# Scalar-engine issue order in the steady-state trip body: expert activations and the hidden-layer normalisation path

A Trainium2 kernel in raw Bass, reviewed for correctness before it was run.

## The reference

~~~python
import numpy as np
import jax
import jax.numpy as jnp
def _softmax(x, axis=-1):
    return jax.nn.softmax(x, axis=axis)
def _gelu(x):
    return jax.nn.gelu(x, approximate=True)
def _silu(x):
    return jax.nn.silu(x)
def _sigmoid(x):
    return jax.nn.sigmoid(x)
def _layernorm(x, axis=-1, eps=1e-05):
    m = jnp.mean(x, axis=axis, keepdims=True)
    v = jnp.var(x, axis=axis, keepdims=True)
    return (x - m) / jnp.sqrt(v + eps)
def _scatter_add(tgt, idx, src, axis=0):
    return tgt.at[idx].add(src)
def _segment_sum(src, seg, n):
    return jax.ops.segment_sum(src, seg, n)
kernel_name = 'mk_adj_ffn_d1_adj_r2_58db5b'
def setup_inputs(seed: int=0):
    np.random.seed(seed)
    _w = jnp.asarray
    def _rec_inputs():
        import jax
        import jax.numpy as jnp
        _gk = jax.random.key(seed)
        x = 7.22e-05 + 1 * jax.random.normal(jax.random.fold_in(_gk, 1), (16, 512, 256), jnp.float32)
        _w = (1.0 + jnp.arange(512, dtype=jnp.float32)) ** (-0.5)
        _w = _w / _w.mean()
        _pij = jnp.clip(0.00390625 * _w[:, None] * _w[None, :], 0.0, 1.0)
        _a = jax.random.uniform(jax.random.fold_in(_gk, 2), (16, 512, 512)) < _pij
        _a = jnp.logical_or(_a, jnp.swapaxes(_a, -1, -2))
        _a = jnp.logical_or(_a, jnp.eye(512, dtype=bool))
        _af = _a.astype(jnp.float32)
        _af = _af * jax.random.uniform(jax.random.fold_in(_gk, 3), (16, 512, 512), jnp.float32, 0.05, 1)
        adj = _af
        return (x, adj)
    x, adj = _rec_inputs()
    def _L0_gnn_setup():
        import jax, jax.numpy as jnp
        import numpy as np
        EPS_LN = 1e-05
        def hypergraph_conv(x, adj, W, b):
            N, C, _ = adj.shape
            H = (adj != 0).astype(x.dtype)
            w = adj.reshape(N, -1)[:, :C]
            xw = jnp.einsum('ncd,hd->nch', x, W)
            Dn = jnp.einsum('nce,ne->nc', H, w)
            Dn = jnp.where(Dn > 0, 1.0 / Dn, 0.0)
            Be = H.sum(axis=1)
            Be = jnp.where(Be > 0, 1.0 / Be, 0.0)
            m = Be[:, :, None] * jnp.einsum('nce,nch->neh', H, xw)
            out = Dn[:, :, None] * jnp.einsum('nce,neh->nch', H, m)
            return out + b
        def layer_norm(x, g, b):
            mu = jnp.mean(x, axis=-1, keepdims=True)
            var = jnp.var(x, axis=-1, keepdims=True)
            return (x - mu) * jax.lax.rsqrt(var + EPS_LN) * g + b
        key = jax.random.key(seed)
        ks = jax.random.split(key, 4)
        N, C, Din, Dh, Dout = (16, 512, 256, 512, 256)
        x = jax.random.normal(ks[0], (N, C, Din), dtype=jnp.float32)
        adj = jax.random.uniform(ks[1], (N, C, C), dtype=jnp.float32, minval=0.1, maxval=1.0)
        W1 = jax.random.normal(ks[2], (Dh, Din), dtype=jnp.float32) * (1.0 / np.sqrt(Din))
        b1 = jnp.zeros((Dh,), dtype=jnp.float32)
        gamma = jnp.ones((Dh,), dtype=jnp.float32)
        beta = jnp.zeros((Dh,), dtype=jnp.float32)
        W2 = jax.random.normal(ks[3], (Dout, Dh), dtype=jnp.float32) * (1.0 / np.sqrt(Dh))
        b2 = jnp.zeros((Dout,), dtype=jnp.float32)
        return {'x': x, 'adj': adj, 'W1': W1, 'b1': b1, 'gamma': gamma, 'beta': beta, 'W2': W2, 'b2': b2}
    _L0_gnn_all = _L0_gnn_setup()
    _L0_gnn_in = {k: v for k, v in _L0_gnn_all.items() if k in ('W1', 'b1', 'gamma', 'beta', 'W2', 'b2')}
    del _L0_gnn_all
    def _L0_ffn_setup():
        import jax, jax.numpy as jnp
        import numpy as np
        B, S, DIM, E, K = (8, 4096, 256, 4, 2)
        EPS = 1e-06
        key = jax.random.key(seed)
        ks = jax.random.split(key, 4)
        scale = 0.02
        return {'x': jax.random.normal(ks[0], (B, S, DIM), dtype=jnp.float32), 'router_w': jax.random.normal(ks[1], (DIM, E), dtype=jnp.float32) * scale, 'router_b': jnp.zeros((E,), jnp.float32), 'expert_w': jax.random.normal(ks[2], (E, DIM, DIM), dtype=jnp.float32) * scale, 'expert_b': jnp.zeros((E, DIM), jnp.float32), 'out_w': jax.random.normal(ks[3], (DIM, DIM), dtype=jnp.float32) * scale, 'out_b': jnp.zeros((DIM,), jnp.float32), 'norm_w': jnp.ones((DIM,), jnp.float32)}
    _L0_ffn_all = _L0_ffn_setup()
    _L0_ffn_in = {k: v for k, v in _L0_ffn_all.items() if k in ('router_w', 'router_b', 'expert_w', 'expert_b', 'out_w', 'out_b', 'norm_w')}
    del _L0_ffn_all
    return {'x': x, 'adj': adj, 'L0_gnn_W1': _L0_gnn_in['W1'], 'L0_gnn_b1': _L0_gnn_in['b1'], 'L0_gnn_gamma': _L0_gnn_in['gamma'], 'L0_gnn_beta': _L0_gnn_in['beta'], 'L0_gnn_W2': _L0_gnn_in['W2'], 'L0_gnn_b2': _L0_gnn_in['b2'], 'L0_ffn_router_w': _L0_ffn_in['router_w'], 'L0_ffn_router_b': _L0_ffn_in['router_b'], 'L0_ffn_expert_w': _L0_ffn_in['expert_w'], 'L0_ffn_expert_b': _L0_ffn_in['expert_b'], 'L0_ffn_out_w': _L0_ffn_in['out_w'], 'L0_ffn_out_b': _L0_ffn_in['out_b'], 'L0_ffn_norm_w': _L0_ffn_in['norm_w']}
def reference(x, adj, L0_gnn_W1, L0_gnn_b1, L0_gnn_gamma, L0_gnn_beta, L0_gnn_W2, L0_gnn_b2, L0_ffn_router_w, L0_ffn_router_b, L0_ffn_expert_w, L0_ffn_expert_b, L0_ffn_out_w, L0_ffn_out_b, L0_ffn_norm_w):
    import jax
    import jax.numpy as jnp
    def _L0_gnn_ref(x, adj, W1, b1, gamma, beta, W2, b2):
        import jax, jax.numpy as jnp
        import numpy as np
        EPS_LN = 1e-05
        def hypergraph_conv(x, adj, W, b):
            N, C, _ = adj.shape
            H = (adj != 0).astype(x.dtype)
            w = adj.reshape(N, -1)[:, :C]
            xw = jnp.einsum('ncd,hd->nch', x, W)
            Dn = jnp.einsum('nce,ne->nc', H, w)
            Dn = jnp.where(Dn > 0, 1.0 / Dn, 0.0)
            Be = H.sum(axis=1)
            Be = jnp.where(Be > 0, 1.0 / Be, 0.0)
            m = Be[:, :, None] * jnp.einsum('nce,nch->neh', H, xw)
            out = Dn[:, :, None] * jnp.einsum('nce,neh->nch', H, m)
            return out + b
        def layer_norm(x, g, b):
            mu = jnp.mean(x, axis=-1, keepdims=True)
            var = jnp.var(x, axis=-1, keepdims=True)
            return (x - mu) * jax.lax.rsqrt(var + EPS_LN) * g + b
        h = jax.nn.relu(hypergraph_conv(x, adj, W1, b1))
        h = layer_norm(h, gamma, beta)
        y = hypergraph_conv(h, adj, W2, b2)
        return y + x
    def _L0_ffn_ref(x, router_w, router_b, expert_w, expert_b, out_w, out_b, norm_w):
        import jax, jax.numpy as jnp
        import numpy as np
        B, S, DIM, E, K = (8, 4096, 256, 4, 2)
        EPS = 1e-06
        b, s, d = x.shape
        logits = x @ router_w + router_b
        topw, topi = jax.lax.top_k(logits, K)
        topw = jax.nn.softmax(topw, axis=-1)
        t = b * s
        xf = x.reshape(t, d)
        idx = topi.reshape(t, K)
        w = topw.reshape(t, K).astype(x.dtype)
        mask = jnp.zeros((t, E), x.dtype).at[jnp.arange(t)[:, None], idx].set(w)
        h = jax.nn.silu(jnp.einsum('td,edh->teh', xf, expert_w) + expert_b)
        comb = jnp.einsum('te,teh->th', mask, h)
        out = comb @ out_w + out_b
        y = xf + out
        rms = jnp.sqrt(jnp.mean(y * y, axis=-1, keepdims=True) + EPS)
        return (norm_w * (y / rms)).reshape(b, s, d)
    x = x + _L0_gnn_ref(_layernorm(x, axis=-1), adj, L0_gnn_W1, L0_gnn_b1, L0_gnn_gamma, L0_gnn_beta, L0_gnn_W2, L0_gnn_b2)
    x = x + _L0_ffn_ref(_layernorm(x, axis=-1), L0_ffn_router_w, L0_ffn_router_b, L0_ffn_expert_w, L0_ffn_expert_b, L0_ffn_out_w, L0_ffn_out_b, L0_ffn_norm_w)
    return x
_drawn_inputs = setup_inputs
def setup_inputs(seed=0):
    import zlib
    import numpy as np
    out = dict(_drawn_inputs(seed))
    spreads = {'L0_gnn_b1': (0.0, 0.1),
     'L0_gnn_gamma': (1.0, 0.2),
     'L0_gnn_beta': (0.0, 0.1),
     'L0_gnn_b2': (0.0, 0.474),
     'L0_ffn_router_b': (0.0, 2.0),
     'L0_ffn_expert_b': (0.0, 0.8),
     'L0_ffn_out_b': (0.0, 1.81),
     'L0_ffn_norm_w': (1.0, 0.6)}
    factors = {'L0_ffn_router_w': 8.0, 'L0_ffn_expert_w': 8.0, 'L0_ffn_out_w': 8.0}
    for name, (base, spread) in spreads.items():
        noise = np.random.default_rng([zlib.crc32(name.encode()), seed]).standard_normal(out[name].shape)
        drawn = base * np.exp(spread * noise) if base else spread * noise
        out[name] = jnp.asarray(drawn.astype(out[name].dtype))
    for name, factor in factors.items():
        out[name] = (out[name] * factor).astype(out[name].dtype)
    return out
~~~

## The kernel before

This version passed the check below.

Parts that the change does not touch are left out, as marked.

~~~python
from contextlib import ExitStack
import concourse.bass as bass
from concourse import mybir
ALU = mybir.AluOpType
ACT = mybir.ActivationFunctionType
F32 = mybir.dt.float32
F16 = mybir.dt.float16
BF16 = mybir.dt.bfloat16
I32 = mybir.dt.int32
X = mybir.AxisListType.X
P = 128
EPS_LN = 1e-5
EPS_RMS = 1e-6
XS = 2.0 ** 11
A2S = 2.0 ** -9
HS = 2.0 ** 10
WS = 2.0 ** 13
VS = 2.0 ** -19
def build(nc, x, adj, adjt, wrow, w1t, b1, gamma, beta, w2t, b2, rw, rb, ew, eb, ow, ob, nw, out):
    N, C, D = x.shape[0], adj.shape[1], x.shape[3]
    DH = w1t.shape[1]
    NE = ew.shape[1]
    CT, KD, KH = C // P, D // P, DH // P
    CG = 2
    assert (C, D, DH, NE) == (512, 256, 512, 4)
    with ExitStack() as ctx:
        def sb(name, shape, dt):
            return ctx.enter_context(nc.sbuf_tensor(name, shape, dt))
        def sem(name):
            return ctx.enter_context(nc.semaphore(name))
        bank = [ctx.enter_context(nc.psum_tensor(f"bank{i}", [P, 512], F32)) for i in range(8)]
        A1_BANK, D_BANK, A2_BANK, DEG_BANK = (0, 3), 2, (4, 1), 7
        DEG = slice(64, 64 + CT)
        A3_BANK, HNT_BANK, V_BANK, U_BANK, B3_BANK = (0, 3, 4, 1), (2, 0, 2, 0), (1, 2), (3, 4), (1, 2)
        XT_BANK, R_BANK, E_BANK, O_BANK = (5, 6), 7, (5, 6, 7, 5, 6, 7, 5, 6), (6, 7)
        MT_BANK, MB_BANK = 2, (3, 4, 3, 4)
# ... lines 37 to 162 left out
        LAST = N - 1
        def last_silu(e):
            return (silu if e < 2 else r)[:, 2 * (e % 2):2 * (e % 2) + 2, :]
        T_E, T_XT, T_R, T_MB, T_O, T_ROW = (1, 2, 5), (5, 0), (3, 4), ((6, 7), (0, 3)), (6, 7, 4, 5), CG * P
# ... lines 167 to 230 left out
        def _(gp):
# ... lines 232 to 264 left out
            ALL = slice(0, CT)
# ... lines 266 to 272 left out
                gp.wait_ge(wp_dn, 3)
                tt(wr2[:, :, :], wr1[:, :, :], wparts[:, :, :, 1], ALU.subtract).then_inc(wp_dn, 1)
                gp.wait_ge(wp_dn, 4)
                nc.gpsimd.tensor_copy(wparts[:, :, :, 2], wr2[:, :, :]).then_inc(wp_dn, 1)
                gp.wait_ge(wp_dn, 5)
            def prep_x(g, again=True):
                if again:
                    gp.wait_ge(d_rdy, g)
                root(xstat, xmv, xve, xrs, xnm, xnb, xrs_st, g, 4, 0, ALL, 1, 1)
                if not again:
                    split_w()
                nc.gpsimd.tensor_copy(wcur[:, :, :], wparts[:, g, :, :]).then_inc(w_cur, 1)
            def add_x(g):
                gp.wait_ge(xn_kept, 16 * g + 16)
                gp.dma_start(xb[:, :, :], x[g], accum_op=ALU.add).then_inc(xb_x, 16)
            def add_b2(g):
                gp.wait_ge(xb_x, 16 * g + 16)
                tt(spare_p[:, :], mone[:, 0:1], mone[:, 0:1], ALU.mult)
                gp.dma_start(xb[:, :, :], b2, accum_op=ALU.add).then_inc(xb_dn, 16)
            def add_x2(f):
                gp.wait_ge(x2_dn, 4 * f + 4)
                gp.wait_ge(x2o_set, 16 * f + 16)
                tt(spare_p[:, :], mone[:, 0:1], mone[:, 0:1], ALU.mult)
                gp.dma_start(x2o[:, :, :], x2[:, :, :], accum_op=ALU.add).then_inc(x2o_dn, 16)
            def roots_y(f, s, k):
                gp.wait_ge(sq_dn, 4 * f + s.stop)
                tt(yme[:, s], yms[:, s], epsrms[:, s], ALU.add).then_inc(rr_st, 1)
                gp.wait_ge(rr_st, 2 * f + k + 1)
                tt(yrr[:, s], yme[:, s], mhalf[:, s], ALU.pow).then_inc(rr_st, 1)
            def add_yf(q, j):
                s = slice(CG * j, CG * j + CG)
                gp.wait_ge(yf_dn, 4 * q + CG * j + CG)
                if j == 0:
                    gp.wait_ge(x1_st, 16 * q + 16)
                gp.dma_start(out[q][:, s, :], yf[:, s, :], accum_op=ALU.add).then_inc(out_st, 16)
            prep_x(0, again=False)
            def body(gp, g, conv, ffn, late, prep):
                f, q = g - 1, g - 2
                if late:
                    for j in range(2):
                        add_yf(q, j)
                if prep and ffn:
                    prep_x(g + 1)
                if ffn:
                    add_x2(f)
                if conv and ffn:
                    add_x(g)
                if conv:
                    for t in range(CT):
                        root(hstat, hmv, hve, hrs, hnm, hnb, hrs_st, g, 16, 4 * t, slice(t, t + 1), 4, t + 1)
                    if not ffn:
                        add_x(g)
                        prep_x(g + 1)
                    add_b2(g)
                if ffn and prep:
                    roots_y(f, ALL, 0)
                if conv:
                    for j in range(2):
                        root(ystat, ymv, yve, yrs, ynm, ynb, yrs_st, g, 8, 4 * j, slice(CG * j, CG * j + CG), 2, j + 1)
            def tail(gp):
                gp.wait_ge(x2_dn, 4 * LAST + 4)
                gp.wait_ge(last_ob, 16)
                tt(spare_p[:, :], mone[:, 0:1], mone[:, 0:1], ALU.mult)
                gp.dma_start(xin[:, :, :], x2[:, :, :], accum_op=ALU.add).then_inc(x2o_dn, 16)
                roots_y(LAST - 1, ALL, 0)
                s = slice(0, T_ROW)
                for e in range(1, NE):
                    gp.wait_ge(comb_st, 7 * LAST + e + 1)
                    if e > 1:
                        gp.wait_ge(last_sum, e - 1)
                    tt(comb[:, :, s], comb[:, :, s], last_silu(e)[:, :, s], ALU.add).then_inc(last_sum, 1)
                for j in range(2):
                    add_yf(LAST - 1, j)
                for j in range(2):
                    roots_y(LAST, slice(CG * j, CG * j + CG), 2 * j)
            steps(gp, body, tail)
        @block.scalar
        def _(act):
            af = nc.scalar.activation
            def prep_x(g, tiles, again=True):
                if tiles[0] == 0:
                    act.wait_ge(xrs_st, 4 * g + 4)
                    if again:
                        act.wait_ge(xn_kept, 16 * g)
                        act.wait_ge(xs_lo, g)
                for t in tiles:
                    af(xn[:, t, :], xin[:, t, :], ACT.Identity, bias=xnb[:, t:t + 1],
                       scale=xrs[:, t:t + 1]).then_inc(xn_dn, 1)
            def prep_x_hi(g, again=True):
                act.wait_ge(xn_dn, 4 * g + 4)
                if again:
                    act.wait_ge(a1_rdy, 2 * g)
                af(xsh[:, :, :], xn[:, :, :], ACT.Copy, scale=XS).then_inc(xs_hi, 1)
            act.wait_ge(tables, 1)
            af(ysq[:, 0:1], epsln[:, 0:1], ACT.Silu).then_inc(table_set, 1)
            def flat3(t):
                return t[:, :, :].rearrange("p k n -> p (k n)")
            def setup_abs_a():
                act.wait_ge(a_in, 32)
                af(absbuf[:, 0, :], flat3(w1f), ACT.Abs).then_inc(a_abs, 1)
            def setup_abs_b():
                act.wait_ge(b_in, 48)
                for k in range(KH):
                    af(w2g[:, k, :], w2f[:, k, :], ACT.Copy, scale=gam[:, k:k + 1]).then_inc(b_abs, 1)
            def setup_abs_b2():
                act.wait_ge(b_abs, KH)
                af(absbuf[:, 1, :], flat3(w2g), ACT.Abs).then_inc(b_abs, 1)
            setup_abs_b()
            prep_x(0, range(CT), again=False)
            prep_x_hi(0, again=False)
            setup_abs_a()
            setup_abs_b2()
            def setup_abs_ew():
                act.wait_ge(c_in, 16 * 6)
                af(silu[:, :, :].rearrange("p k n -> p (k n)"), flat3(ewf), ACT.Abs).then_inc(c_abs, 1)
            def setup_abs_c():
                af(x2[:, 0:2, :], owf[:, :, :], ACT.Abs).then_inc(c_abs, 1)
                af(x2[:, 2, 0:KD * NE], flat3(rwf), ACT.Abs).then_inc(c_abs, 1)
            def setup_hi(s_scale, parts, s_hi):
                act.wait_ge(s_scale, 1)
                for full, hi, col in parts:
                    af(hi[:, :, :], full[:, :, :], ACT.Copy, scale=wsc[:, col:col + 1]).then_inc(s_hi, 1)
            def expert(act, f, i):
                act.wait_ge(e_rdy, 8 * f + i + 1)
                if i >= 4:
                    act.wait_ge(comb_st, 7 * f + (1 if i < 6 else 3))
                af(silu[:, i % 4, :], bank[E_BANK[i]][:, :], ACT.Silu, bias=ebcol[:, i:i + 1],
                   scale=ksc[:, 2:3]).then_inc(silu_dn, 1)
            def mask_copy(act, f):
                act.wait_ge(mt_rdy, f + 1)
                af(mt16[:, :], bank[MT_BANK][:, 0:256].bitcast(F16), ACT.Copy).then_inc(mt_cp, 1)
            def relu(act, g, t):
                act.wait_ge(z_dn, 4 * g + t + 1)
                af(r[:, t, :], z[:, t, :], ACT.Relu).then_inc(relu_dn, 1)
            def norm_h(act, g, t):
                act.wait_ge(hrs_st, 16 * g + 4 * t + 4)
                af(hn[:, t, :], r[:, t, :], ACT.Identity, bias=hnb[:, t:t + 1],
                   scale=hrs[:, t:t + 1]).then_inc(hn_dn, 1)
            def hnt_part(act, g, t):
                act.wait_ge(hnt_rdy, 4 * g + t + 1)
                af(hnth[:, t, :], bank[HNT_BANK[t]][:, :], ACT.Copy, scale=HS).then_inc(hnt_hi, 1)
            def v_part(act, g, j):
                act.wait_ge(v_rdy, 2 * g + j + 1)
                af(vh[:, CG * j:CG * j + CG, :], bank[V_BANK[j]][:, :].rearrange("p (t d) -> p t d", t=CG),
                   ACT.Copy, scale=VS).then_inc(v_hi, 1)
            def ct_part(act, f, j):
                act.wait_ge(comb_st, 7 * f + 7)
                s = slice(256 * j, 256 * j + 256)
                af(cth[:, :, s], comb[:, :, s], ACT.Copy, scale=ksc[:, 5:6]).then_inc(ct_hi, 1)
            def squares(act, f, j):
                act.wait_ge(y_dn, 2 * f + j + 1)
                for t in range(CG * j, CG * j + CG):
                    if t > 0:
                        act.wait_ge(sq_dn, 4 * f + t)
                    af(ysq[:, :], y[:, t, :], ACT.Square, scale=D ** -0.5, accum_out=yms[:, t:t + 1]).then_inc(sq_dn, 1)
            def a1_part(act, g, j):
                act.wait_ge(be_dn, g + 1)
                act.wait_ge(a1_rdy, 2 * g + j + 1)
                for e in range(CG * j, CG * j + CG):
                    af(a1h[:, e, :], bank[A1_BANK[j]][:, D * (e % CG):D * (e % CG) + D], ACT.Copy,
                       scale=be[:, e:e + 1]).then_inc(a1_hi, 1)
            def x2_part(act, f, j):
                act.wait_ge(yrs_st, 8 * f + 4 * j + 4)
                for t in range(CG * j, CG * j + CG):
                    af(x2[:, t, :], x1[:, t, :], ACT.Identity, bias=ynb[:, t:t + 1],
                       scale=yrs[:, t:t + 1]).then_inc(x2_dn, 1)
            def body(act, g, conv, ffn, late, prep):
                f = g - 1
                if conv:
                    a1_part(act, g, 0)
                if ffn:
                    x2_part(act, f, 0)
                if conv:
                    a1_part(act, g, 1)
                if conv and not ffn:
                    setup_hi(a_scale, ((w1f, w1h, W1),), a_hi)
                if ffn:
                    x2_part(act, f, 1)
                if conv and ffn and not late:
                    setup_hi(c_scale, ((ewf, ewh, EX),), c_hi)
                if ffn:
                    for j in range(2):
                        act.wait_ge(xt_rdy, 2 * f + j + 1)
                        af(xth[:, :, 256 * j:256 * j + 256],
                           bank[XT_BANK[j]][:, :].rearrange("p (k c) -> p k c", k=KD),
                           ACT.Copy, scale=XS).then_inc(xt_hi, 1)
                if conv:
                    for k in range(KD):
                        act.wait_ge(a2_rdy, 2 * g + k + 1)
                        af(a2h[:, k, :], bank[A2_BANK[k]][:, :], ACT.Copy, scale=A2S).then_inc(a2_hi, 1)
                    if not ffn:
                        setup_abs_ew()
                        setup_hi(b_scale, ((w2g, w2h, W2),), b_hi)
                if ffn:
                    expert(act, f, 0)
                if prep and ffn:
                    prep_x(g + 1, (0, 1))
                if ffn:
                    act.wait_ge(arg_dn, f + 1)
                    af(th[:, :, :], arg[:, :, :], ACT.Tanh).then_inc(th_dn, 1)
                if prep and ffn:
                    prep_x(g + 1, (2, 3))
                if conv:
                    relu(act, g, 0)
                    relu(act, g, 1)
                if ffn:
                    expert(act, f, 1)
                if prep and ffn:
                    prep_x_hi(g + 1)
                if ffn:
                    mask_copy(act, f)
                if conv:
                    relu(act, g, 2)
                    if not ffn:
                        norm_h(act, g, 0)
                if ffn:
                    expert(act, f, 2)
                if conv:
                    if ffn:
                        norm_h(act, g, 0)
                    relu(act, g, 3)
                if ffn:
                    expert(act, f, 3)
                if conv:
                    norm_h(act, g, 1)
                if ffn:
                    expert(act, f, 4)
                if conv:
                    if not ffn:
                        hnt_part(act, g, 0)
                    norm_h(act, g, 2)
                    if not ffn:
                        setup_abs_c()
                if ffn:
                    expert(act, f, 5)
                if conv:
                    if ffn:
                        hnt_part(act, g, 0)
                    else:
                        hnt_part(act, g, 1)
                    norm_h(act, g, 3)
                if conv:
                    if ffn:
                        hnt_part(act, g, 1)
                if ffn:
                    expert(act, f, 6)
                    expert(act, f, 7)
                if conv:
                    hnt_part(act, g, 2)
                    hnt_part(act, g, 3)
                    v_part(act, g, 0)
                if ffn:
                    ct_part(act, f, 0)
                    ct_part(act, f, 1)
                if conv:
                    v_part(act, g, 1)
                if conv:
                    for e in range(CT):
                        if e % CG == 0:
                            act.wait_ge(u_rdy, 2 * g + e // CG + 1)
                        af(uh[:, e, :], bank[U_BANK[e // CG]][:, D * (e % CG):D * (e % CG) + D], ACT.Copy,
                           scale=be[:, e:e + 1]).then_inc(u_hi, 1)
                if conv and not ffn:
                    prep_x(g + 1, range(CT))
                    prep_x_hi(g + 1)
                    setup_hi(c_scale, ((rwf, rwh, RW), (owf, owh, OW)), c_hi)
                if ffn and prep:
                    squares(act, f, 0)
                    squares(act, f, 1)
            def last_experts(act, h, e):
                c = slice(T_ROW * h, T_ROW * h + T_ROW)
                act.wait_ge(e_rdy, 8 * LAST + 4 * h + e + 1)
                for m in range(2):
                    i = 2 * e + m
                    b = bank[T_E[(4 * h + e) % 3]][:, T_ROW * m:T_ROW * m + T_ROW]
                    af(last_silu(e)[:, m, c], b, ACT.Silu, bias=ebcol[:, i:i + 1], scale=ksc[:, 2:3]).then_inc(silu_dn, 1)
            def last_xt(act, h):
                act.wait_ge(xt_rdy, 2 * LAST + h + 1)
                af(xth[:, :, T_ROW * h:T_ROW * h + T_ROW],
                   bank[T_XT[h]][:, :].rearrange("p (k c) -> p k c", k=KD), ACT.Copy, scale=XS).then_inc(xt_hi, 1)
            def last_tanh(act, h):
                s = slice(CG * h, CG * h + CG)
                act.wait_ge(arg_dn, LAST + h + 1)
                af(th[:, s, :], arg[:, s, :], ACT.Tanh).then_inc(th_dn, 1)
            def last_mask(act, h):
                act.wait_ge(mt_rdy, LAST + h + 1)
                af(mt16[:, T_ROW * h:T_ROW * h + T_ROW], bank[T_R[h]][:, 0:P].bitcast(F16), ACT.Copy).then_inc(mt_cp, 1)
            def last_ct(act, h):
                if h == 0:
                    act.wait_ge(last_sum, 3)
                else:
                    act.wait_ge(comb_st, 7 * LAST + 11)
                c = slice(T_ROW * h, T_ROW * h + T_ROW)
                af(cth[:, :, c], comb[:, :, c], ACT.Copy, scale=ksc[:, 5:6]).then_inc(ct_hi, 1)
            def tail(act):
                x2_part(act, LAST, 0)
                last_xt(act, 0)
                x2_part(act, LAST, 1)
                squares(act, LAST - 1, 0)
                squares(act, LAST - 1, 1)
                last_tanh(act, 0)
                last_xt(act, 1)
                last_experts(act, 0, 0)
                last_experts(act, 0, 1)
                last_mask(act, 0)
                last_tanh(act, 1)
                last_experts(act, 0, 2)
                last_experts(act, 0, 3)
                last_mask(act, 1)
                last_experts(act, 1, 0)
                last_experts(act, 1, 1)
                last_ct(act, 0)
                last_experts(act, 1, 2)
                last_experts(act, 1, 3)
                last_ct(act, 1)
                for t in range(CT):
                    act.wait_ge(last_y, t + 1)
                    act.wait_ge(sq_dn, 4 * LAST + t)
                    af(ysq[:, :], y[:, t, :], ACT.Square, scale=D ** -0.5, accum_out=yms[:, t:t + 1]).then_inc(sq_dn, 1)
            steps(act, body, tail)
        @block.vector
        def _(dve):
            v = nc.vector
            TT, TS, STT = v.tensor_tensor, v.tensor_scalar, v.scalar_tensor_tensor
            count = [0]
            def done(ins):
                count[0] += 1
                ins.then_inc(own, 1)
                dve.wait_ge(own, count[0])
            def flat(t):
                return t.rearrange("p t e j -> p (t e j)")
            def prep_h(g, again=True):
                dve.wait_ge(adj_in, 16 * g + 16)
                if again:
                    dve.wait_ge(u_rdy, 2 * g)
                TS(h16[:, :, :], adjin[:, :, :], 0.0, None, ALU.not_equal).then_inc(h_made, 1)
            def prep_ht(g):
                dve.wait_ge(adjt_in, 16 * g + 16)
                TS(ht16[:, :, :], adjtin[:, :, :], 0.0, None, ALU.not_equal).then_inc(ht_made, 1)
            def prep_x_stats(g):
                dve.wait_ge(x_in, 16 * g + 16)
                for t in range(CT):
                    v.bn_stats(xbn[:, t, :], xin[:, t, :]).then_inc(xbn_dn, 1)
            def prep_x_aggr(g, again=True):
                dve.wait_ge(xbn_dn, 4 * g + 4)
                if again:
                    dve.wait_ge(xrs_st, 4 * g)
                v.memset(spare[:, :], 0.0)
                for t in range(CT):
                    ins = v.bn_aggr(xmv[:, t, :], xbn[:, t, :])
                ins.then_inc(xstat, 1)
            def prep_x_lo(g):
                dve.wait_ge(xs_hi, g + 1)
                STT(xsl[:, :, :], xn[:, :, :], XS, xsh[:, :, :], ALU.mult, ALU.subtract).then_inc(xs_lo, 1)
            prep_x_stats(0)
            prep_x_aggr(0, again=False)
            def setup_scales(cols, paired):
                c0 = cols.start
                if paired:
                    done(TT(pmax[:, c0:c0 + 1], pmax[:, c0:c0 + 1], pmax[:, c0 + 1:c0 + 2], ALU.max))
                done(TS(pmax[:, cols], pmax[:, cols], 1e-30, 1e30, ALU.max, ALU.min))
                done(TS(pw[:, cols].bitcast(I32), pmax[:, cols].bitcast(I32), 0x7F800000, None, ALU.bitwise_and))
                done(v.reciprocal(ipw[:, cols], pw[:, cols]))
                done(TS(wsc[:, cols], ipw[:, cols], WS, None, ALU.mult))
            def setup_lo(s_hi, n, parts, s_lo):
                dve.wait_ge(s_hi, n)
                for full, hi, lo, col in parts:
                    STT(lo[:, :, :], full[:, :, :], wsc[:, col:col + 1], hi[:, :, :], ALU.mult,
                        ALU.subtract).then_inc(s_lo, 1)
            def largest(s_turn, cols, i, s_top):
                n = cols.stop - cols.start
                dve.wait_ge(s_turn, 1)
                done(v.reduce_max(top[0:n, i:i + 1], bank[5][0:n, P * i:P * i + P], X))
                TS(topd[0:n, i, 0:n], ident[0:n, 0:n], top[0:n, i:i + 1], None, ALU.mult).then_inc(s_top, 1)
            def setup_mag_a():
                dve.wait_ge(a_abs, 1)
                v.reduce_max(mags[:, W1:W1 + 1], absbuf[:, 0, :], X).then_inc(a_mag, 1)
            def setup_scale_a():
                dve.wait_ge(a_max, 1)
                done(v.tensor_copy(pmax[:, W1:W1 + 1], bank[5][:, 384:385]))
                setup_scales(slice(W1, W1 + 1), False)
                v.tensor_scalar(ksc[:, 0:1], pw[:, W1:W1 + 1], 1.0 / (XS * A2S * WS), None, ALU.mult).then_inc(a_scale, 1)
                dve.wait_ge(a_scale, 1)
            def mag_small(src, n, cols, scale):
                done(STT(babs[:, 0:n], src[:, 0:n], -1.0, src[:, 0:n], ALU.mult, ALU.max))
                done(v.reduce_max(mags[:, cols:cols + 1], babs[:, 0:n], X))
                done(TS(mags[:, cols:cols + 1], mags[:, cols:cols + 1], scale, None, ALU.mult))
            def setup_mag_b():
                dve.wait_ge(tables, 17)
                dve.wait_ge(b_abs, KH + 1)
                done(v.reduce_max(mags[:, W2:W2 + 1], absbuf[:, 1, :], X))
                dve.wait_ge(bw_rdy, 1)
                done(v.tensor_copy(bwcol[:, :], bank[6][:, 0:D // P]))
                done(STT(babs[:, 0:D // P], bwcol[:, :], -1.0, bwcol[:, :], ALU.mult, ALU.max))
                done(v.reduce_max(mags[:, VB:VB + 1], babs[:, 0:D // P], X))
                TS(mags[:, VB:VB + 1], mags[:, VB:VB + 1], 1.0 / DH, None, ALU.mult).then_inc(b_mag, 1)
            def setup_bias(src, n, col, scale, parts, s_dn):
                done(TS(bval[:, 0:n], src[:, :], wsc[:, col:col + 1], scale, ALU.mult, ALU.mult))
                for part in range(3):
                    ins = v.tensor_copy(parts[:, part, :], bval[:, 0:n])
                    if part < 2:
                        done(ins)
                        done(TT(bval[:, 0:n], bval[:, 0:n], parts[:, part, :], ALU.subtract))
                ins.then_inc(s_dn, 1)
                dve.wait_ge(s_dn, 1)
            def setup_scale_b():
                dve.wait_ge(b_max, 1)
                done(v.tensor_copy(pmax[:, W2:VB + 1], bank[5][:, 392:394]))
                setup_scales(slice(W2, VB + 1), True)
                v.tensor_scalar(ksc[:, 1:2], pw[:, W2:W2 + 1], 1.0 / (HS * WS * VS), None, ALU.mult).then_inc(b_scale, 1)
                dve.wait_ge(b_scale, 1)
            def setup_mag_ew():
                dve.wait_ge(c_abs, 1)
                v.reduce_max(mags[:, EX:EX + 1], silu[:, :, :].rearrange("p k n -> p (k n)"), X)
                for t in range(1, CT):
                    v.tensor_copy(rbb[:, t, :], rbb[:, 0, :])
                mag_small(ebcol, NE * D // P, EB, 1.0 / D)
            def setup_mag_c():
                dve.wait_ge(c_abs, 3)
                v.reduce_max(mags[:, OW:OW + 1], x2[:, 0:2, :].rearrange("p k n -> p (k n)"), X)
                v.reduce_max(mags[:, RW:RW + 1], x2[:, 2, 0:KD * NE], X).then_inc(c_mag, 1)
            def setup_scale_c():
                dve.wait_ge(c_max, 1)
                done(v.tensor_copy(pmax[:, EX:RW + 1], bank[5][:, 400:404]))
                setup_scales(slice(EX, RW + 1), True)
                TS(ksc[:, 2:3], pw[:, EX:EX + 1], 1.0 / (XS * WS), None, ALU.mult)
                TS(ksc[:, 3:4], pw[:, OW:OW + 1], 2.0 ** -5 / WS, pw[:, EX:EX + 1], ALU.mult, ALU.mult)
                TS(ksc[:, 4:5], pw[:, RW:RW + 1], 1.0 / (XS * WS), None, ALU.mult)
                TS(ksc[:, 5:6], ipw[:, EX:EX + 1], 2.0 ** 5, None, ALU.mult).then_inc(c_scale, 1)
                dve.wait_ge(c_scale, 1)
            prep_h(0, again=False)
# ... lines 704 to 1364 left out
def kernel(x, adj, L0_gnn_W1, L0_gnn_b1, L0_gnn_gamma, L0_gnn_beta, L0_gnn_W2, L0_gnn_b2, L0_ffn_router_w,
# ... lines 1366 to 1399 left out
    args = [nc.dram_tensor(k, a.shape, mybir.dt.from_np(a.dtype), kind="ExternalInput").ap() for k, a in arrays.items()]
    res = nc.dram_tensor("out", (n, P, c // P, d), F32, kind="ExternalOutput").ap()
# ... lines 1402 to 1405 left out
~~~

## The change

The change reorders the scalar engine's instruction stream within one trip. The second expert's Silu now follows the Tanh directly, ahead of the next graph's `prep_x` tiles 2 and 3 and the first two `relu` calls, so that its PSUM bank and `silu` slot are served sooner. The stretch around the fifth and sixth experts is also made lighter, so that the expert and hidden-transpose evacuations follow one another more closely. The arithmetic is meant to stay the same.

~~~diff
--- before.py
+++ after.py
@@ -469,15 +469,14 @@
                     prep_x(g + 1, (0, 1))
                 if ffn:
                     act.wait_ge(arg_dn, f + 1)
                     af(th[:, :, :], arg[:, :, :], ACT.Tanh).then_inc(th_dn, 1)
+                    expert(act, f, 1)
                 if prep and ffn:
                     prep_x(g + 1, (2, 3))
                 if conv:
                     relu(act, g, 0)
                     relu(act, g, 1)
-                if ffn:
-                    expert(act, f, 1)
                 if prep and ffn:
                     prep_x_hi(g + 1)
                 if ffn:
                     mask_copy(act, f)
@@ -499,9 +498,8 @@
                     expert(act, f, 4)
                 if conv:
                     if not ffn:
                         hnt_part(act, g, 0)
-                    norm_h(act, g, 2)
                     if not ffn:
                         setup_abs_c()
                 if ffn:
                     expert(act, f, 5)
~~~

## The check

The check is the build for the chip, then a run in the instruction-level simulator with its race detector on. The run must end, and the outputs must be finite and agree with the reference within bounds. The ways it can end:

A. it passes
B. a data race: two accesses to the same memory (SBUF, PSUM or DRAM) that nothing orders, a PSUM bank conflict among them
C. a semaphore race: a wait that different increments can meet, or an increment or clear that is not ordered with a wait and can change what the wait sees
D. deadlock or hang: instructions wait on each other for ever, whether the build finds the cycle, the simulator stops, or the run times out
E. NaN or inf turns up in an output or on the way
F. wrong values: finite, but they differ from the reference by more than the check allows
G. a read of memory that was never written or still holds another tile's data, or an access out of bounds
H. the build refuses the kernel: no space, an operand or instruction that the hardware rules do not allow, or a check of the builder such as low-precision accumulation
I. the chip stops the program with an error

## The review, before the run

**Moved `expert(act, f, 1)`.** It still runs after `expert(act, f, 0)` and before `expert(act, f, 2)`, so `silu_dn` rises in the same order, eight per trip.
- Its wait is unchanged: `act.wait_ge(e_rdy, 8 * f + i + 1)`, that is 8f+2.
- It overwrites `silu[:, 1, :]`. From trip g=2 on, that slot's previous readers finished before `ct_part` of the previous trip passed `act.wait_ge(comb_st, 7 * f + 7)`; on trip g=1 the last reader is setup's `reduce_max`, which the wait on `c_scale` in trip g=0 covers. Safe.
- It reads bank 6 (`E_BANK[1]`) earlier, which can only free the bank earlier.
- The new order could deadlock only if expert 1's matmuls waited on this trip's `relu(0)` or `relu(1)`. Expert 0 already uses all 512 columns of `xth`. `r` feeds `norm_h` and apparently the hidden statistics, not the experts. The tensor program is not shown, so a little doubt remains.

**`relu`, `mask_copy`, `prep_x`, `prep_x_hi`.** Their relative order and counts are unchanged: `relu_dn` 4 per trip, `mt_cp` 1, `xn_dn` 4.

**`hnt_part`, `v_part`, `ct_part`.** Each is still called as often as before, and the waits are the same.

**`norm_h`.** This deserves the least trust. The old body called `norm_h` for tiles 0, 1, 2 and 3. The second hunk deletes `norm_h(act, g, 2)`, and neither hunk puts it back. In the new body:
- `norm_h(act, g, 0)` runs once, on one of two branches.
- `norm_h(act, g, 1)` runs before expert 4.
- `norm_h(act, g, 3)` runs after `hnt_part(act, g, 0)` or `hnt_part(act, g, 1)`.
- Nothing visible writes `hn[:, 2, :]`.

`hn_dn` therefore rises by three per trip instead of four.

**Trip g=0 with numbers.** The original first trip ran `hnt_part(0)` before `norm_h(2)` and `norm_h(3)`. The transposes must therefore be released tile by tile, almost certainly by `hn_dn >= 4*g + t + 1`.

1. `norm_h(0)` and `norm_h(1)` bring `hn_dn` to 2. Transposes 0 and 1 run, and `hnt_part(0)` and `hnt_part(1)` pass.
2. `norm_h(3)` waits for `hrs_st >= 16`, which GpSimd supplies independently, and raises `hn_dn` to 3.
3. The wait meant for tile 2 (`>= 3`) is now met by tile 3's increment. The tensor engine transposes `hn[:, 2, :]`, which no `norm_h` has written. On the first trip it holds the simulator's NaN fill, unless hidden setup used `hn` as scratch.
4. `hnt_rdy` reaches 3, and `hnt_part(2)` copies that NaN through `af(hnth[:, t, :], bank[HNT_BANK[t]][:, :], ACT.Copy, scale=HS)`.
5. Tile 3's transpose waits for `hn_dn >= 4`, which never comes in this trip. ScalarE then stops in `hnt_part(3)` on `act.wait_ge(hnt_rdy, 4 * g + t + 1)`, needing 4. The next `norm_h` lies behind that wait, so the two engines wait on each other for ever.

There are thus two failures on the first trip, in a fixed order. The non-finite tile passes through the transpose and the ScalarE copy, and only then does the circular wait close. A simulator that stops on a non-finite intermediate reports the first. If it checks only outputs, or if `hn` had held finite scratch, it reports the hang. Success would need a hidden writer of tile 2 that also increments `hn_dn`, and nothing visible suggests one.

**Races.** `hn_dn` is visibly incremented only by ScalarE, in program order, so its waits are not ambiguous to a detector. Tile 2 has no writer, so there is no pair of accesses to race on. The moved expert adds no unordered pair.

**Build.** No shape, dtype, allocation or operand changes.

**Numerics.** Scales are unchanged. Finite wrong values would require the run to end, which step 5 prevents.

Chances: A 2%, B 1%, C 1%, D 36%, E 43%, F 1%, G 15%, H 1%, I 0%.

Forecast: E

## The result

The version produced NaN or inf.

~~~text
NonfiniteError: bank2 has 65536 nan elements, 100%
~~~

## The repair

A later version passed the same check. Against the failing version:

~~~diff
--- before.py
+++ after.py
@@ -464,42 +464,40 @@
                         setup_abs_ew()
                         setup_hi(b_scale, ((w2g, w2h, W2),), b_hi)
                 if ffn:
                     expert(act, f, 0)
                 if prep and ffn:
                     prep_x(g + 1, (0, 1))
                 if ffn:
                     act.wait_ge(arg_dn, f + 1)
                     af(th[:, :, :], arg[:, :, :], ACT.Tanh).then_inc(th_dn, 1)
-                    expert(act, f, 1)
                 if prep and ffn:
                     prep_x(g + 1, (2, 3))
                 if conv:
                     relu(act, g, 0)
                     relu(act, g, 1)
                 if prep and ffn:
                     prep_x_hi(g + 1)
+                if conv:
+                    relu(act, g, 2)
+                    norm_h(act, g, 0)
+                if ffn:
+                    expert(act, f, 1)
+                if conv:
+                    relu(act, g, 3)
+                    norm_h(act, g, 1)
                 if ffn:
                     mask_copy(act, f)
-                if conv:
-                    relu(act, g, 2)
-                    if not ffn:
-                        norm_h(act, g, 0)
-                if ffn:
                     expert(act, f, 2)
                 if conv:
-                    if ffn:
-                        norm_h(act, g, 0)
-                    relu(act, g, 3)
+                    norm_h(act, g, 2)
                 if ffn:
                     expert(act, f, 3)
-                if conv:
-                    norm_h(act, g, 1)
                 if ffn:
                     expert(act, f, 4)
                 if conv:
                     if not ffn:
                         hnt_part(act, g, 0)
                     if not ffn:
                         setup_abs_c()
                 if ffn:
                     expert(act, f, 5)
~~~

## Which parts matter

Each of these was run through the same check:

- only the part of the repair at lines 473 to 473 (from `expert(act, f, 1)`) of the failing version: produced NaN or inf, as before
- only the part of the repair at lines 481 to 496 (from `if ffn:`) of the failing version: failed with a data race ("PsumBankConflict: PSUM bank conflict (core 0): PE WRITE(bank7) and the earlier Activation READ(bank7) both use PSUM bank 7, partitions 0-31, and nothing orders them: the earlier instruction is Activation instruction #78 and engine PE is only synchronized with Activation instructions through #77. Two engines may not access one 2048-byte PSUM bank within the same 32-partition quadrant at the same time, reads included and whether or not their bytes overlap (here partitions 0-127 on Activation and 0-127 on PE): the bank is one single-ported RAM per partition")

## Why

**The fault.** The second hunk of the change deletes `norm_h(act, g, 2)`, and no line puts it back. The body still calls `norm_h` for tiles 0, 1 and 3, so nothing shown writes `hn[:, 2, :]`. `hn_dn` then rises by three per trip instead of four.

**How the message comes about.** On trip g=0, `conv` is true and `ffn` is false. ScalarE issues `norm_h` 0 and 1, `hnt_part` 0 and 1, `norm_h` 3, then `hnt_part` 2 and 3.

The tensor program is left out. A wait on `hn_dn` of the form 4g+t+1 fits the code: tile 2's transpose needs 3, and `norm_h(act, g, 3)` brings the count to 3. The transpose then reads a tile that was never written, which the simulator fills with NaN.

The tool's text fits this. `HNT_BANK` is `(2, 0, 2, 0)`, so tile 2 goes to bank 2. A tile of 128 partitions by 512 columns transposes into 65536 elements, the whole bank: "bank2 has 65536 nan elements, 100%".

**What removes it.** The added `norm_h(act, g, 2)`, between experts 2 and 3, gives tile 2 its writer and restores four increments. It cures the fault rather than silencing the check. That line is in the part at lines 481 to 496.

**What the runs of parts decide.**
- Line 473 alone still gave NaN. It only removes `expert(act, f, 1)` after the Tanh, leaves tile 2 without a writer, and changes nothing when `ffn` is false.
- Lines 481 to 496 alone reported no NaN but a conflict on bank 7. That part adds its own `expert(act, f, 1)` while the one at line 473 stays, so the expert is issued twice.

The second result can be counted out. Take each `af` call as one instruction, starting from 1, and assume the hidden `steps` issues trip g=0 and then g=1 and adds nothing. Setup gives 12, and trip g=0 brings the total to 48. In trip g=1 the two calls of expert 1 are #66 and #74, `mask_copy` is #77 and expert 2 is #78. Expert 2 reads bank `E_BANK[2]`, which is 7, and #77, #78 and bank 7 are the numbers in the message.

After the duplicate, `silu_dn` has reached 3 before expert 2 has run. A tensor-engine wait for 3, meant to say that expert 2 has left bank 7, would be met too early. That wait is inferred, because its code is left out.

So line 473 has to go with this repair because the repair issues expert 1 elsewhere. The moves of `relu` 2 and 3, of `norm_h` 0 and 1, of `mask_copy` and of expert 1 have nothing to do with the NaN. By the code, the smallest repair of the NaN is to put `norm_h(act, g, 2)` back where it stood and leave the rest of the change alone (not run).

**Not settled.** The message names neither the trip nor the instruction. No run shows whether expert 1 directly after the Tanh is safe once tile 2 is restored.

## On a chip

By the code, with the wait inferred above, it would do harm: tile 2's transpose would take whatever bytes `hn[:, 2, :]` held. If the hidden wait for tile 3 needs a count of four, `hnt_part(act, g, 3)`, which stands before the next trip's `norm_h` in ScalarE's order, would then wait for ever. The Trainium skill's page on debugging hangs lists unsatisfiable semaphore waits as a cause of kernel-level hangs; that this kernel would end so was not run.

## The review in hindsight

The review was right in cause and letter. The deciding step was counting the `norm_h` calls by tile: "The second hunk deletes `norm_h(act, g, 2)`, and neither hunk puts it back." It then saw that tile 3's increment would meet the wait meant for tile 2, which puts the NaN ahead of the hang and picks E over D.

One step was left undone. `HNT_BANK` was printed as `(2, 0, 2, 0)`, so the review could have named bank 2 as the first bank to go bad, all 512 columns of it.

Its remark on the moved expert, that the new order could deadlock only if expert 1's matmuls waited on `relu(0)` or `relu(1)`, leaves out `prep_x` tiles 2 and 3, which expert 1 now also precedes; the point remains open. No run isolates that move.

## What to carry to other kernels

When a change reorders calls in a body with several flag branches, list every call by tile before and after, for each flag combination, and look for any call dropped or doubled. A dropped call leaves its tile without a writer. A doubled one raises a counting semaphore early, which is the likely reason for the half-applied repair's conflict on bank 7. A counting semaphore does not say which tile is ready, so a later tile's increment can release the reader of the missing one.
